# A change to a kernel

A Trainium2 kernel in raw Bass. Each change is traced through the code before it is run; then its result is given, and at the end why.

## The inputs

From the reference program:

~~~python
kernel_name = 'mk_adj_preln_d2_adj_128_09f548'
~~~

The reference program's inputs, by name, type and shape:

~~~text
x: float32 [8, 2048, 128]
adj: float32 [8, 2048, 2048]
nodemask: int32 [8, 2048]
L0_gnn_W: float32 [128, 256]
L0_gnn_b: float32 [128]
L1_gnn_Wr1: float32 [128, 128]
L1_gnn_Wx1: float32 [128, 128]
L1_gnn_b1: float32 [128]
L1_gnn_g1: float32 [128]
L1_gnn_be1: float32 [128]
L1_gnn_Wr2: float32 [128, 128]
L1_gnn_Wx2: float32 [128, 128]
L1_gnn_b2: float32 [128]
L1_gnn_g2: float32 [128]
L1_gnn_be2: float32 [128]
L1_gnn_Wr3: float32 [128, 128]
L1_gnn_Wx3: float32 [128, 128]
L1_gnn_b3: float32 [128]
L1_gnn_g3: float32 [128]
L1_gnn_be3: float32 [128]
L1_gnn_Wl: float32 [384, 128]
L1_gnn_bl: float32 [128]
~~~

## The kernel

This version passes the check below. Parts that the changes do not touch are left out, as marked.

~~~python
from contextlib import ExitStack
import concourse.bass as bass
from concourse import mybir
ALU = mybir.AluOpType
ACT = mybir.ActivationFunctionType
AX = mybir.AxisListType.X
F32 = mybir.dt.float32
BF16 = mybir.dt.bfloat16
F16 = mybir.dt.float16
I32 = mybir.dt.int32
I8 = mybir.dt.int8
U16 = mybir.dt.uint16
P = 128
B = 8
N = 2048
NB = N // P
COLS = B * NB
WORD = 16
WB = P // WORD
WORDS = N // WORD
Q = 4
G = NB // Q
ROUNDS = 5
RING = 2
RANKS = 4
# ... lines 26 to 30 left out
class Chain:
    def __init__(self, engine, sem, base=0):
        self.engine, self.sem, self.base, self.n = engine, sem, base, 0
    def __call__(self, instruction):
        instruction.then_inc(self.sem, 1)
        self.n += 1
        self.engine.wait_ge(self.sem, self.base + self.n)
HEAD = 8
# ... lines 39 to 48 left out
    def sem(name):
        made.append(ctx.enter_context(nc.semaphore(name + tag)))
        return made[-1]
# ... lines 52 to 57 left out
def constants(nc, ctx, nodemask):
    def sb(name, shape, dt):
        return ctx.enter_context(nc.sbuf_tensor(name, shape, dt))
    c = {
# ... lines 62 to 65 left out
        "word_index": sb("word_index", [P, WORDS], F32),
        "bits": sb("bits", [P, WORD, WB], U16),
# ... lines 68 to 70 left out
    with ExitStack() as inner:
        sem = fresh(nc, inner, "_c")
        mask_int = inner.enter_context(nc.sbuf_tensor("mask_int", [COLS, P], I32))
        mask_rows = inner.enter_context(nc.sbuf_tensor("mask_rows", [COLS, P], F32))
# ... lines 75 to 85 left out
        def _(pool):
            link = Chain(pool, filled)
# ... lines 88 to 96 left out
            link(nc.gpsimd.iota(c["word_index"][:], pattern=[[1, WORDS]], base=0, channel_multiplier=0,
                                allow_small_or_imprecise_dtypes=True))
        @block.vector
        def _(dve):
# ... lines 101 to 103 left out
            nc.vector.tensor_copy(c["mask"][:].rearrange("p b j -> p (b j)"),
                                  mask_ps[:, 0:COLS]).then_inc(mask_copied, 1)
            dve.wait_ge(mask_copied, 1)
        @block.tensor
        def _(pe):
            pe.wait_ge(rows_ready, 1)
            pe.wait_ge(filled, 4)
            nc.tensor.transpose(mask_ps[:, 0:COLS], mask_rows[:], c["ident"][:]).then_inc(mask_turned, 1)
    return c
def norm(nc, c, x, h_out):
    with ExitStack() as ctx:
        def sb(name, shape, dt):
            return ctx.enter_context(nc.sbuf_tensor(name + "_norm", shape, dt))
        sem = fresh(nc, ctx, "_norm")
# ... lines 118 to 135 left out
        def _(sp):
            with sp.Fori(0, B // 2) as pair:
                b = pair * 2
# ... lines 139 to 144 left out
        def _(dve):
            with dve.Fori(0, B // 2) as pair:
                b = pair * 2
                for i in range(2):
                    link = Chain(dve, dve_step, (b + i) * 3)
# ... lines 150 to 159 left out
        def _(act):
            act.sem_inc(h_ready, HEAD)
            for i in range(2):
                act.sem_inc(h_stored[i], 1)
            with act.Fori(0, B // 2) as pair:
                b = pair * 2
# ... lines 166 to 177 left out
def dilate(nc, c, adj, h_in, agg_out, col_bits, deg, own):
    with ExitStack() as ctx:
        def sb(name, shape, dt):
            return ctx.enter_context(nc.sbuf_tensor(name + "_dil", shape, dt))
        def ps(name, shape, dt):
            return ctx.enter_context(nc.psum_tensor(name + "_dil", shape, dt))
        sem = fresh(nc, ctx, "_dil")
# ... lines 185 to 192 left out
        rank = [sb(f"rank{i}", [P, N], F16)[:] for i in range(RANKS - 2)] + [t[:].bitcast(F16) for t in gone]
        hot = [sb(f"hot{i}", [P, 3, N], BF16) for i in range(2)]
        index = sb("index", [P, N], F16)
        weight = sb("weight", [P, WB], BF16)
        weight3 = sb("weight3", [P, WORD, WB], F32)
# ... lines 198 to 200 left out
        restart = sb("restart", [P, B, P], BF16)
        chunk = sb("chunk", [P, B, NB], F32)
        chunk_left = sb("chunk_left", [P, B, NB], F32)
        left = sb("left", [P, B], F32)
        outside = sb("outside", [P, B], F32)
        masked = sb("masked", [P, B], F32)
        num = sb("num", [P, B], I32)
        odd = sb("odd", [P, B], I32)
        t0 = sb("t0", [P, B], F32)
        t1 = sb("t1", [P, B], F32)
        half = sb("half", [P, B], F32)
        last = sb("last", [P, B], F32)
        valid = sb("valid", [P, B], F32)
        none = sb("none", [P, B], F32)
        every = sb("every", [P, B], F32)
        spot = sb("spot", [P, 32], F32)
        spot_t = sb("spot_t", [P, 32], F32)
        spot_max = sb("spot_max", [P, 1], F32)
        spots = sb("spots", [1, 4], F32)
        a2 = sb("a2", [P, B, P], BF16)
        vbs = [sb(f"vb{i}", [P, B, P], BF16) for i in range(2)]
        rk = sb("rk", [P, B, P], BF16)
        q1 = sb("q1", [P, B, P], BF16)
        q2 = sb("q2", [P, B, P], BF16)
        rm = sb("rm", [P, B, P], BF16)
        swapped = q2
        turned = sb("turned", [P, B, P], BF16)
        flag = sb("flag", [1, 1], I32)
        bias = sb("bias", [P, 2, B], F32)
        signs = sb("signs", [P, 2, B], F32)
        pos = sb("pos", [P, 2, B], F32)
        pos_i = sb("pos_i", [P, 2, B], I32)
        high = sb("high", [P, 2, B], I32)
# ... lines 234 to 240 stand in the diff
        sum_full = [sem(f"sum_full{i}") for i in range(RING)]
        sum_used = sem("sum_used")
        agg_ready = sem("agg_ready")
        agg_stored = [sem(f"agg_stored{i}") for i in range(2)]
        sign_ready = sem("sign_ready")
        act_step = sem("act_step")
        set_up = sem("set_up")
        weight_ready = sem("weight_ready")
        row_step = sem("row_step")
        joint_step = sem("joint_step")
        rank_ready = sem("rank_ready")
        signs_ready = sem("signs_ready")
        find_step = sem("find_step")
        hot_ready = sem("hot_ready")
        pack_ready = sem("pack_ready")
        bits_ready = sem("bits_ready")
        SET_UP = 11
        ROW_STEPS = 6
        JOINT_STEPS = 17
        FIND_STEPS = 3
        H = B // 2
        block = ctx.enter_context(nc.Block())
        rows = adj.rearrange("b (j p) n -> b j p n", p=P)
        @block.gpsimd
        def _(pool):
            link = Chain(pool, set_up)
            link(nc.gpsimd.iota(index[:], pattern=[[1, N]], base=0, channel_multiplier=0,
                                allow_small_or_imprecise_dtypes=True))
            link(nc.gpsimd.memset(one[:], 1))
            link(nc.gpsimd.memset(turned[:], 0.0))
            link(nc.gpsimd.memset(col_bits[:].rearrange("p b k w -> p (b k w)").bitcast(I32), 0))
            link(nc.gpsimd.memset(below[:], 1.0))
            link(nc.gpsimd.memset(spot[:], 0.0))
# ... lines 274 to 282 left out
        def _(sp):
            def load_half(j, part):
                with sp.Fori(0, H // 2) as pair:
                    b = pair * 2 + part * H
# ... lines 287 to 289 left out
            def load_sums(graph, half_of):
                for turn in range(B // RING):
                    first = half_of * B + turn * RING
# ... lines 293 to 300 left out
            with sp.Fori(0, B - 1) as graph:
                for half_of in range(2):
                    load_half(graph * 2 + half_of, 1)
                    load_half(graph * 2 + half_of + 1, 0)
                    load_sums(graph, half_of)
            load_half(NB - 2, 1)
            load_half(NB - 1, 0)
            load_sums(B - 1, 0)
            load_half(NB - 1, 1)
            load_sums(B - 1, 1)
        @block.scalar
        def _(act):
            act.sem_inc(sign_ready, HEAD)
            act.sem_inc(bits_ready, HEAD)
            act.sem_inc(act_step, HEAD)
            act.sem_inc(signs_ready, HEAD)
            act.sem_inc(agg_ready, HEAD)
            for i in range(2):
                act.sem_inc(agg_stored[i], 1)
            def signs_of(j, part, first=False):
                with act.Fori(0, H // 2) as pair:
                    b = pair * 2 + part * H
                    for i in range(2):
                        u = j * B + b + i
                        act.wait_ge(nat_full[i], j * (B * 8) + b * 8 + 16)
                        if not first:
                            act.wait_ge(row_step, HEAD + (j * B + b - H) * ROW_STEPS + 4)
                        signs_here = sign[:, bass.ds(pair * 2 + i, 1), :].rearrange("p o n -> p (o n)")
                        nc.scalar.activation(signs_here, nat[i][:], ACT.Sign).then_inc(sign_ready, 1)
                        act.wait_ge(sign_ready, HEAD + u + 1)
                        nc.scalar.activation(nat[i][:], signs_here, ACT.Square,
                                             accum_out=deg[:, b + i, bass.ds(j, 1)]).then_inc(act_step, 1)
            def find_and_store(j):
                with act.Fori(0, B // RANKS) as part:
                    b = part * RANKS
# ... lines 336 to 351 stand in the diff
                    i = g % 2
                    act.wait_ge(agg_stored[i], b * 32 + g // 2 * 16 + 1)
                    nc.scalar.copy(agg[i][:], agg_ps[g][:]).then_inc(agg_ready, 1)
                    act.wait_ge(agg_ready, HEAD + b * G + g + 1)
                    act.dma_start(agg_out[b, g], agg[i][:]).then_inc(agg_stored[i], 16)
            signs_of(0, 0, True)
            signs_of(0, 1)
            with act.Fori(0, B - 1) as graph:
                for half_of in range(2):
                    j = graph * 2 + half_of
                    signs_of(j + 1, 0)
                    find_and_store(j)
                    signs_of(j + 1, 1)
                store_sums(graph)
            signs_of(NB - 1, 0)
            find_and_store(NB - 2)
# ... lines 368 to 379 stand in the diff
                if turn % 2 == 0:
                    pe.wait_ge(h_full[turn // 2], b * 32 + half_of * 16 + 16)
                for i in range(RING):
                    pe.wait_ge(sum_full[i], (b * (NB // RING) + half_of * (B // RING) + turn + 1) * 16)
                    for g in range(G):
                        ins = nc.tensor.matmul(agg_ps[g][:], sum_h[turn // 2][:, turn % 2 * RING + i, :],
                                               sum_rows[i][:, g * Q * P:(g + 1) * Q * P],
                                               start=(half_of == 0 and turn == 0 and i == 0),
                                               stop=(half_of == 1 and turn == B // RING - 1 and i == RING - 1))
                    ins.then_inc(sum_used, 1)
            with pe.Fori(0, B) as graph:
                for half_of in range(2):
                    j = graph * 2 + half_of
                    if half_of == 0:
                        pe.wait_ge(agg_ready, HEAD + graph * G)
                    for turn in range(B // RING):
# ... lines 396 to 408 stand in the diff
        @block.vector
        def _(dve):
            flat = "p b m -> p (b m)"
            dve.sem_inc(row_step, HEAD)
            link = Chain(dve, weight_ready)
            dve.wait_ge(set_up, SET_UP)
            link(nc.vector.tensor_tensor(weight3[:], c["ident"][:].rearrange("p (k w) -> p k w", w=WB),
                                         c["bits"][:], ALU.mult))
            with nc.allow_low_precision("powers of two"):
                link(nc.vector.tensor_reduce(weight[:], weight3[:].rearrange("p k w -> p w k"), AX, ALU.add))
            def full_round(link, vb):
                link(nc.vector.tensor_tensor_scan(rk[:].rearrange(flat), restart[:].rearrange(flat),
                                                  vb[:].rearrange(flat), 0.0, ALU.mult, ALU.add))
                link(nc.vector.tensor_tensor(num[:], rk[:, :, P - 1], outside[:], ALU.add))
                nc.vector.scalar_tensor_tensor(valid[:], num[:], 1.0, masked[:], ALU.is_gt, ALU.mult)
                link(nc.vector.tensor_scalar(odd[:], num[:], 1, None, ALU.bitwise_and))
                nc.vector.tensor_tensor(t0[:], num[:], left[:], ALU.subtract)
                nc.vector.scalar_tensor_tensor(every[:], num[:], T_DIL, valid[:], ALU.is_le, ALU.mult)
                nc.vector.tensor_tensor(t1[:], num[:], odd[:], ALU.add)
                link(nc.vector.tensor_scalar(none[:], valid[:], -NONE, NONE, ALU.mult, ALU.add))
                link(nc.vector.scalar_tensor_tensor(last[:], odd[:], NONE, t0[:], ALU.mult, ALU.add))
                nc.vector.scalar_tensor_tensor(half[:], t1[:], 0.5, left[:], ALU.mult, ALU.subtract)
                link(nc.vector.tensor_tensor(last[:], last[:], none[:], ALU.add))
                nc.vector.scalar_tensor_tensor(last[:], every[:], -3 * NONE, last[:], ALU.mult, ALU.add)
                link(nc.vector.tensor_tensor(half[:], half[:], none[:], ALU.add))
                nc.vector.tensor_tensor(q1[:], rk[:], spread(half[:], P), ALU.is_equal)
                link(nc.vector.tensor_tensor(q2[:], rk[:], spread(last[:], P), ALU.is_ge))
                link(nc.vector.tensor_tensor(q1[:], q1[:], q2[:], ALU.max))
                link(nc.vector.tensor_tensor(rm[:], q1[:], vb[:], ALU.mult))
            def turn_rows(link, new):
                link(nc.vector.transpose(swapped[:].rearrange(flat), rm[:].rearrange(flat)))
                for top in range(0, P, 32):
                    for under in range(top, P, 32):
                        ins = nc.vector.tensor_copy(turned[under:under + 32, :, top:top + 32],
                                                    swapped[top:top + 32, :, under:under + 32])
                link(ins)
# ... lines 445 to 447 left out
                                                    new[:].rearrange(flat), ALU.mult, ALU.not_equal,
                                                    accum_out=spot[:, 0:1]))
                link(nc.vector.transpose(spot_t[:], spot[:]))
                link(nc.vector.tensor_reduce(spot_max[:], spot_t[:], AX, ALU.max))
                for quad in range(4):
                    ins = nc.vector.tensor_copy(spots[:, quad:quad + 1], spot_max[32 * quad:32 * quad + 1, :])
                link(ins)
                nc.vector.tensor_reduce(flag[:], spots[:], AX, ALU.max)
                dve.drain()
                return dve.value_load(flag[0:1, 0:1], min_val=0, max_val=P * B)
            def settle(depth):
                def link(ins):
                    dve.drain()
                old, new = vbs[depth % 2], vbs[(depth + 1) % 2]
                if depth < ROUNDS:
                    full_round(link, new)
                    turn_rows(link, old)
                    changed = look(link, new, old)
                    with dve.If(changed > 0):
                        settle(depth + 1)
                else:
                    with dve.Fori(0, P):
                        full_round(link, new)
                        turn_rows(link, new)
            with dve.Fori(0, NB) as j:
                for part in range(2):
                    with dve.Fori(0, H // 2) as pair:
                        b = pair * 2 + part * H
                        count = (j * B + b) * ROW_STEPS + HEAD
                        done = 0
                        def step(ins):
                            nonlocal done
                            ins.then_inc(row_step, 1)
# ... lines 481 to 487 stand in the diff
                                                         c["bits"][:].unsqueeze(1).broadcast_to([P, NB, WORD, WB]),
                                                         ALU.bitwise_and))
                        for i in range(2):
                            dve.wait_ge(sign_ready, HEAD + j * B + b + i + 1)
                            step(nc.vector.tensor_tensor(v[:, b + i, :], sign[:, pair * 2 + i, :], gone[i][:], ALU.is_gt))
                        size = P // 2
                        for i in range(2):
                            v_chunks = v[:, b + i, :].rearrange("p (k m) -> p k m", m=P)
                            step(nc.vector.tensor_tensor(halved[i][:], v_chunks[:, :, 0:size], v_chunks[:, :, size:P], ALU.add))
                        for size in (P // 4, P // 8):
                            for i in range(2):
                                step(nc.vector.tensor_tensor(halved[i][:, :, 0:size], halved[i][:, :, 0:size],
                                                             halved[i][:, :, size:2 * size], ALU.add))
                        for i in range(2):
                            step(nc.vector.tensor_reduce(chunk[:, b + i, :], halved[i][:, :, 0:size], AX, ALU.add))
                        assert done == 2 * ROW_STEPS
                dve.wait_ge(row_step, HEAD + (j + 1) * B * ROW_STEPS)
                link = Chain(dve, joint_step, j * JOINT_STEPS)
                link(nc.vector.tensor_tensor(chunk_left[:], chunk[:], repeat(below[:, j, :], B), ALU.mult))
                nc.vector.tensor_reduce(t0[:], chunk[:], AX, ALU.add)
                link(nc.vector.tensor_reduce(left[:], chunk_left[:], AX, ALU.add))
                nc.vector.tensor_tensor(outside[:], t0[:], chunk[:, :, j], ALU.subtract)
                nc.vector.tensor_scalar(masked[:], c["mask"][:, :, j], 0.0, None, ALU.not_equal)
                link(nc.vector.tensor_tensor(a2[:], v[:, :, bass.ds(j * P, P)], repeat(upper2[:], B), ALU.mult))
                link(nc.vector.tensor_scalar(vbs[0][:], v[:, :, bass.ds(j * P, P)], 1.0, None, ALU.mult))
                full_round(link, vbs[0])
                turn_rows(link, vbs[1])
                assert link.n == JOINT_STEPS
                def loose(ins):
                    dve.drain()
                changed = look(loose, vbs[0], vbs[1])
                with dve.If(changed > 0):
                    settle(0)
                nc.vector.tensor_tensor(vbs[0][:], a2[:], turned[:], ALU.is_gt)
                dve.drain()
                nc.vector.tensor_scalar(v[:, :, bass.ds(j * P, P)], vbs[0][:], 1.0, None, ALU.mult)
                nc.vector.scalar_tensor_tensor(half[:], every[:], NONE, half[:], ALU.mult, ALU.add)
                nc.vector.scalar_tensor_tensor(last[:], every[:], 4 * NONE, last[:], ALU.mult, ALU.add)
                nc.vector.tensor_scalar(t0[:], left[:], -1.0, 0.5, ALU.mult, ALU.add)
                dve.drain()
# ... lines 528 to 544 stand in the diff
                                            ALU.logical_shift_right, ALU.logical_shift_left)
                    nc.vector.tensor_scalar(low[:, :, these], pos_i[:, :, these], WB - 1, None, ALU.bitwise_and)
                    link(nc.vector.tensor_scalar(bit[:, :, these], pos_i[:, :, these], 3, WORD - 1,
                                                 ALU.logical_shift_right, ALU.bitwise_and))
                    link(nc.vector.tensor_tensor(bit[:, :, these], one[:, :, these], bit[:, :, these],
                                                 ALU.logical_shift_left))
                    for t in range(2):
# ... lines 552 to 566 stand in the diff
            return ctx.enter_context(nc.sbuf_tensor(name + "_first", shape, dt))
        sem = fresh(nc, ctx, "_first")
        LOADS = 4
        h = [sb(f"h{i}", [P, Q, P]) for i in range(LOADS)]
        x_in = [sb(f"x_in{i}", [P, Q, P]) for i in range(LOADS)]
        agg = [sb(f"agg{i}", [P, Q, P]) for i in range(LOADS)]
        h_t = [sb(f"h_t{i}", [P, Q, P]) for i in range(2)]
        z = [sb(f"z{i}", [P, Q, P]) for i in range(2)]
        x2 = [sb(f"x2{i}", [P, Q, P]) for i in range(2)]
        centred = [sb(f"centred{i}", [P, Q, P]) for i in range(2)]
        r = [sb(f"r{i}", [P, Q, P]) for i in range(2)]
        waste = [sb(f"waste{i}", [P, P], BF16) for i in range(Q)]
        mean = [sb(f"mean{i}", [P, Q]) for i in range(2)]
        ss = [sb(f"ss{i}", [P, Q]) for i in range(2)]
        root = [sb(f"root{i}", [P, Q]) for i in range(2)]
        inv = [sb(f"inv{i}", [P, Q]) for i in range(2)]
        turn_ps, a_ps, z_ps = ([ctx.enter_context(nc.psum_tensor(f"{name}{i}_first", [P, Q, P], F32))
                                for i in range(2)] for name in ("turn_ps", "a_ps", "z_ps"))
        loaded = [sem(f"loaded{i}") for i in range(LOADS)]
        x2_stored = [sem(f"x2_stored{i}") for i in range(2)]
        r_stored = [sem(f"r_stored{i}") for i in range(2)]
        turn_ready = sem("turn_ready")
        ht_ready = sem("ht_ready")
        products = sem("products")
        emptied = sem("emptied")
        step = sem("step")
        x2_ready = sem("x2_ready")
        centred_ready = sem("centred_ready")
        ss_ready = sem("ss_ready")
        root_ready = sem("root_ready")
        inv_ready = sem("inv_ready")
        r_ready = sem("r_ready")
        block = ctx.enter_context(nc.Block())
        UNITS = 2 * G
# ... lines 601 to 603 left out
        def all_units(engine, unit):
            for n in range(UNITS):
                unit(0, n, True)
            with engine.Fori(1, BODIES) as body:
# ... lines 608 to 612 left out
        def _(sp):
            with sp.Fori(0, BODIES) as body:
# ... lines 615 to 623 left out
        def _(pe):
            with pe.Fori(0, BODIES) as body:
# ... lines 626 to 642 left out
        def _(act):
            act.sem_inc(r_ready, HEAD)
            for i in range(2):
                act.sem_inc(x2_stored[i], 1)
                act.sem_inc(r_stored[i], 1)
# ... lines 648 to 670 left out
            def unit(body, n, first):
                u, i = body * UNITS + n, n % 2
                act.wait_ge(turn_ready, u + 1)
                nc.scalar.copy(h_t[i][:], turn_ps[i][:]).then_inc(ht_ready, 1)
# ... lines 675 to 688 left out
        def _(dve):
            dve.sem_inc(emptied, HEAD)
            dve.sem_inc(x2_ready, HEAD)
            link = Chain(dve, step)
# ... lines 693 to 697 left out
            def unit(body, n, first):
                u, i = body * UNITS + n, n % 2
                b, g = body * 2 + n // G, n % G
                link = Chain(dve, step, 1 + u * 3)
# ... lines 702 to 717 left out
def weights(nc, c, tag, w, prev):
    with ExitStack() as ctx:
        def sb(name, shape, dt=F32):
            return ctx.enter_context(nc.sbuf_tensor(name + tag, shape, dt))
        sem = fresh(nc, ctx, tag)
# ... lines 723 to 791 left out
        def _(dve):
            link = Chain(dve, step)
# ... lines 794 to 826 left out
def layer(nc, c, L, adj, turned_adj, r_in, r_out, k):
    MASK, DEEP = L == 1, L >= 2
    ZW = 2 * P if DEEP else P
    W = Q * P
    with ExitStack() as ctx:
        def sb(name, shape, dt=F32):
            return ctx.enter_context(nc.sbuf_tensor(name + f"_L{L}", shape, dt))
        def ps(name, shape, dt=F32):
            return ctx.enter_context(nc.psum_tensor(name + f"_L{L}", shape, dt))
        sem = fresh(nc, ctx, f"_L{L}")
        HALF = NB // 2
        STAGES = 1 if MASK else 2
        stage = [sb(f"stage{i}", [P, NB, P]) for i in range(STAGES)]
        piece = [sb(f"piece{i}", [P, HALF, W]) for i in range(4)]
        r_t = [sb(f"r_t{i}", [P, W]) for i in range(2)]
        agg = [sb(f"agg{i}", [P, W]) for i in range(2)]
        z = [sb(f"z{i}", [P, Q, P]) for i in range(2)]
        r = [sb(f"r{i}", [P, Q, P]) for i in range(2)]
        waste = [sb(f"waste{i}", [P, P], BF16) for i in range(Q)]
        ss = sb("ss", [P, Q])
        root = sb("root", [P, Q])
        inv = sb("inv", [P, Q])
        r_sq = sb("r_sq", [P, Q, P])
        if MASK:
            nat = [sb(f"nat{i}", [P, N]) for i in range(2 * Q)]
            word1 = sb("word1", [P, WORDS])
            word2 = sb("word2", [P, WORDS])
            words = sb("words", [P, WORDS], U16)
            words2 = sb("words2", [P, WORDS], U16)
            gone = sb("gone", [P, N], U16)
            row_sum = sb("row_sum", [P, Q])
            row_max = sb("row_max", [P, Q])
        if DEEP:
            extra = [sb(f"extra{i}", [P, Q, P]) for i in range(2)]
        turn_ps = ps("turn_ps", [P, W])
        agg_ps = [ps(f"agg_ps{i}", [P, W]) for i in range(1 if MASK else 2)]
        a_ps = ps("a_ps", [P, Q, P])
# ... lines 864 to 870 stand in the diff
        r_stored = [sem(f"r_stored{i}") for i in range(2)]
        half_used = sem("half_used")
        turn_ready = sem("turn_ready")
        rt_ready = sem("rt_ready")
        aggs_ready = sem("aggs_ready")
        a_ready = sem("a_ready")
        z_ready = sem("z_ready")
        mask_ready = sem("mask_ready")
        mask_step = sem("mask_step")
        piece_turned = sem("piece_turned")
        piece_moved = sem("piece_moved")
        dve_step = sem("dve_step")
        end_step = sem("end_step")
        ss_ready = sem("ss_ready")
        root_ready = sem("root_ready")
        inv_ready = sem("inv_ready")
        r_ready = sem("r_ready")
        extra_ready = sem("extra_ready")
        pool_step = sem("pool_step")
        added = sem("added")
        once = sem("once")
        block = ctx.enter_context(nc.Block())
        UNITS = 2 * G
        BODIES = B // 2
        adj_rows = adj.rearrange("b (k p) n -> b k p n", p=P)
        def all_units(engine, unit, tail):
            for n in range(UNITS):
                unit(0, n, True)
            with engine.Fori(1, BODIES) as body:
                for n in range(UNITS):
                    unit(body, n, False)
            tail()
        def back(body, n, by):
            return (body, n - by) if n >= by else (body - 1, n - by + UNITS)
        LAST = BODIES - 1
        @block.sync
        def _(sp):
            with sp.Fori(0, BODIES) as body:
                for n in range(UNITS):
                    u = body * UNITS + n
                    b, g = body * 2 + n // G, n % G
                    if MASK:
                        for q in range(Q):
                            if q == 0:
                                sp.wait_ge(piece_turned, NB * HEAD + (u - 1) * NB)
# ... lines 916 to 923 stand in the diff
                            sp.wait_ge(half_used, 2 * HEAD + 2 * (u - 2) + h + 1)
                            sp.dma_start(piece[i][:], turned_adj[b, g, :, h * HALF:(h + 1) * HALF, :]
                                         ).then_inc(piece_full[i], 16)
        @block.tensor
        def _(pe):
            pe.sem_inc(half_used, 2 * HEAD)
            if MASK:
                pe.sem_inc(piece_turned, NB * HEAD)
            def post_a(body, n):
                u = body * UNITS + n
                pe.wait_ge(aggs_ready, u + 1)
                pe.wait_ge(z_ready, HEAD + u)
                for q in range(Q):
                    ins = nc.tensor.matmul(a_ps[:, q, :], agg[n % 2][:, q * P:(q + 1) * P], k["wA"][:],
                                           start=True, stop=True)
                ins.then_inc(a_ready, 1)
            def post_z(body, n):
                u = body * UNITS + n
                pe.wait_ge(rt_ready, u + 1)
                pe.wait_ge(z_ready, HEAD + u)
                for q in range(Q):
                    nc.tensor.matmul(z_ps[:, q, :], r_t[n % 2][:, q * P:(q + 1) * P], k["wZ"][:, 0:ZW],
                                     start=True, stop=True)
            def unit(body, n, first):
                    u = body * UNITS + n
                    g, s = n % G, n // G % STAGES
# ... lines 950 to 955 stand in the diff
                            pe.wait_ge(piece_moved, HEAD + u * NB + m + 1)
                        ins = nc.tensor.matmul(agg_ps[n % len(agg_ps)][:], stage[s][:, m, :],
                                               piece[i][:, m % HALF, :], start=(m == 0), stop=(m == NB - 1))
# ... lines 959 to 965 stand in the diff
                    if MASK:
                        pe.wait_ge(mask_ready, (u + 1) * Q)
                    for m in range(NB + 2):
                        if MASK and m < NB:
                            pe.wait_ge(piece_moved, HEAD + u * NB + m - 3)
                            for q in range(Q):
                                ins = nc.tensor.transpose(piece_ps[m % 4][:, q * P:(q + 1) * P],
                                                          nat[(n % 2) * Q + q][:, m * P:(m + 1) * P], c["ident"][:])
                            ins.then_inc(piece_turned, 1)
                        if m == 2 and MASK and before:
                            pe.wait_ge(aggs_ready, u)
                        if m >= 2:
                            sum_block(m - 2)
                        if m == 6 and before:
                            if MASK:
                                post_z(*before)
                            post_a(*before)
                        if m == 13 and not MASK:
                            post_z(body, n)
            def tail():
                if MASK:
                    post_z(LAST, UNITS - 1)
                post_a(LAST, UNITS - 1)
            all_units(pe, unit, tail)
        @block.scalar
        def _(act):
            act.sem_inc(r_ready, HEAD)
            for i in range(2):
                act.sem_inc(r_stored[i], 1)
            if MASK:
                act.sem_inc(piece_moved, HEAD)
                for i in range(4):
                    act.sem_inc(piece_stored[i], 1)
# ... lines 999 to 1019 left out
            def unit(body, n, first):
# ... lines 1021 to 1024 left out
                nc.scalar.copy(r_t[n % 2][:], turn_ps[:]).then_inc(rt_ready, 1)
                if MASK:
                    for m in range(NB):
                        i = 2 * (n % 2) + m // HALF
                        if m % HALF == 0:
                            act.wait_ge(piece_stored[i], (body * (UNITS // 2) + n // 2) * 16 + 1)
                        act.wait_ge(piece_turned, NB * HEAD + u * NB + m + 1)
                        nc.scalar.copy(piece[i][:, m % HALF, :], piece_ps[m % 4][:]).then_inc(piece_moved, 1)
                        if m % HALF == HALF - 1:
                            act.wait_ge(piece_moved, HEAD + u * NB + m + 1)
                            h = m // HALF
                            act.dma_start(turned_adj[b, g, :, h * HALF:(h + 1) * HALF, :],
# ... lines 1037 to 1044 left out
                act.wait_ge(half_used, 2 * (HEAD + u + 1))
                nc.scalar.copy(agg[n % 2][:], agg_ps[n % len(agg_ps)][:]).then_inc(aggs_ready, 1)
# ... lines 1047 to 1058 left out
        def _(dve):
            dve.sem_inc(z_ready, HEAD)
            def post_z(body, n):
                u, i = body * UNITS + n, n % 2
                b, g = body * 2 + n // G, n % G
                link = Chain(dve, dve_step, u * 2)
# ... lines 1065 to 1090 left out
            def unit(body, n, first):
# ... lines 1092 to 1095 left out
                    if MASK:
                        PER = 5 * Q + 2
                        link = Chain(dve, mask_step, u * PER)
                        for q in range(Q):
# ... lines 1100 to 1102 left out
                            nc.vector.tensor_scalar(word1[:], c["word_index"][:], own(0), own(1), ALU.is_equal, ALU.mult)
                            link(nc.vector.tensor_scalar(word2[:], c["word_index"][:], own(2), own(3), ALU.is_equal, ALU.mult))
                            link(nc.vector.scalar_tensor_tensor(words[:], word1[:], own(4), word2[:], ALU.add, ALU.add))
                            link(nc.vector.tensor_tensor(words2[:], words[:], k["col_bits"][:, b, m, :], ALU.bitwise_or))
                            link(nc.vector.tensor_tensor(
                                gone[:].rearrange("p (k o w) -> p k o w", o=WORD, w=WB),
                                words2[:].rearrange("p (k w) -> p k w", w=WB).unsqueeze(2).broadcast_to([P, NB, WORD, WB]),
                                c["bits"][:].unsqueeze(1).broadcast_to([P, NB, WORD, WB]), ALU.bitwise_and))
                            dve.wait_ge(nat_full[i], (body * (UNITS // 2) + n // 2 + 1) * 16)
                            link(nc.vector.scalar_tensor_tensor(nat[i][:], gone[:], 0.0, nat[i][:], ALU.is_equal, ALU.mult,
                                                                accum_out=row_sum[:, q:q + 1]))
                            nc.vector.sem_inc(mask_ready, 1)
# ... lines 1115 to 1135 left out
        def _(pool):
            pool.sem_inc(added, HEAD)
            link = Chain(pool, once)
            for s in k["sums"]:
                link(nc.gpsimd.memset(s[:], 0.0))
            with pool.Fori(0, BODIES) as body:
                for n in range(UNITS):
# ... lines 1143 to 1145 left out
                    link = Chain(pool, pool_step, u * (3 if DEEP else 2))
# ... lines 1147 to 1156 left out
                    pool.sem_inc(added, 1)
def finish(nc, c, r_in, k, out):
    with ExitStack() as ctx:
        def sb(name, shape, dt=F32):
            return ctx.enter_context(nc.sbuf_tensor(name + "_fin", shape, dt))
        sem = fresh(nc, ctx, "_fin")
# ... lines 1163 to 1183 left out
        def _(sp):
            with sp.Fori(0, B) as b:
                for g in range(G):
                    sp.wait_ge(out_ready, HEAD + b * G + g - G + 1)
                    sp.dma_start(r[g][:], r_in[b, :, g * Q:(g + 1) * Q, :]).then_inc(loaded[g], 16)
                    sp.dma_start(x2[g][:], k["x2"][b, :, g * Q:(g + 1) * Q, :]).then_inc(loaded[g], 16)
        @block.tensor
        def _(pe):
# ... lines 1192 to 1209 left out
            with pe.Fori(1, B) as b:
# ... lines 1211 to 1215 left out
        def _(act):
            for i in range(2):
                act.sem_inc(stored[i], 1)
            def move(b, g):
                act.wait_ge(turn_ready, b * G + g + 1)
                nc.scalar.copy(r_t[g % 2][:], turn_ps[g % 2][:]).then_inc(rt_ready, 1)
# ... lines 1222 to 1228 left out
            with act.Fori(1, B) as b:
# ... lines 1230 to 1236 left out
        def _(pool):
            nc.gpsimd.tensor_tensor(mask2[:], c["mask"][:], c["mask"][:], ALU.mult).then_inc(mask_made, 1)
            with pool.Fori(0, B) as b:
                for g in range(G):
                    u, i = b * G + g, g % 2
                    link = Chain(pool, pool_step, u * 2)
# ... lines 1243 to 1247 left out
                    pool.sem_inc(rest_ready, 1)
        @block.vector
        def _(dve):
            dve.sem_inc(out_ready, HEAD)
            with dve.Fori(0, B) as b:
                for g in range(G):
                    u, i = b * G + g, g % 2
                    link = Chain(dve, dve_step, u * 2)
# ... lines 1256 to 1263 left out
def build(nc, a, out):
# ... lines 1265 to 1267 left out
    with ExitStack() as ctx:
        def sb(name, shape, dt=F32):
            return ctx.enter_context(nc.sbuf_tensor(name, shape, dt))
# ... lines 1271 to 1284 left out
        with ExitStack() as early:
            k["col_bits"] = early.enter_context(nc.sbuf_tensor("col_bits", [P, B, NB, WORDS], U16))
            k["own"] = early.enter_context(nc.sbuf_tensor("own", [P, 5, B, NB], F32))
            norm(nc, c, a["x"], h[0])
            dilate(nc, c, a["adj"], h[0], k["agg"], k["col_bits"], k["deg"], k["own"])
# ... lines 1290 to 1319 left out
~~~

## The check

Each version is built for the chip and then run in the instruction-level simulator with its race detector on. The run must end, and the outputs must be finite and agree with the reference within bounds. A version can fail by a data race, a semaphore race, a deadlock, NaN or inf, wrong values, a read of memory that it has not written, or a refusal by the build. The simulator fills memory that was never written with NaN and refuses most reads of bytes that still belong to an earlier tile.

## Change 1, to the kernel above

~~~diff
--- before.py
+++ after.py
@@ -234,7 +234,7 @@
         low = sb("low", [P, 2, B], I32)
         bit = sb("bit", [P, 2, B], I32)
         one = sb("one", [P, 2, B], I32)
-        pack_ps = [ps(f"pack_ps{i}", [P, 512], F32) for i in range(2)]
+        pack_ps = ps("pack_ps", [P, B, WORDS], F32)
         agg_ps = [ps(f"agg_ps{g}", [P, Q * P], F32) for g in range(G)]
         nat_full = [sem(f"nat_full{i}") for i in range(2)]
         h_full = [sem(f"h_full{i}") for i in range(2)]
@@ -336,16 +336,16 @@
                     for i in range(RANKS):
                         act.wait_ge(rank_ready, j * B + b + i + 1)
                         for t in range(2):
-                            act.wait_ge(signs_ready, HEAD + (j * B + b + i) * 2 + t)
+                            act.wait_ge(signs_ready, HEAD + (j * B + b + i) * 2 + t - 1)
                             nc.scalar.activation((waste[:], rank[i])[t], rank[i], ACT.Sign,
                                                  bias=bias[:, t, bass.ds(b + i, 1)],
                                                  accum_out=signs[:, t, bass.ds(b + i, 1)]).then_inc(signs_ready, 1)
                 with act.Fori(0, B // 2) as pair:
                     b = pair * 2
-                    for i in range(2):
-                        act.wait_ge(pack_ready, HEAD + j * B + b + i + 1)
-                        nc.scalar.copy(col_bits[:, b + i, :, bass.ds(j * WB, WB)],
-                                       pack_ps[i][:, 0:WORDS].rearrange("p (k w) -> p k w", w=WB)).then_inc(bits_ready, 1)
+                    act.wait_ge(pack_ready, j * B + b + 2)
+                    nc.scalar.copy(col_bits[:, bass.ds(b, 2), :, bass.ds(j * WB, WB)],
+                                   pack_ps[:, bass.ds(b, 2), :].rearrange("p b (k w) -> p b k w", w=WB)
+                                   ).then_inc(bits_ready, 1)
             def store_sums(b):
                 act.wait_ge(sum_used, HEAD + (b + 1) * NB)
                 for g in range(G):
@@ -368,12 +368,11 @@
             signs_of(NB - 1, 1)
             find_and_store(NB - 1)
             store_sums(B - 1)
-            act.wait_ge(bits_ready, HEAD + COLS)
+            act.wait_ge(bits_ready, HEAD + COLS // 2)
             for i in range(2):
                 act.wait_ge(agg_stored[i], B * G // 2 * 16 + 1)
         @block.tensor
         def _(pe):
-            pe.sem_inc(pack_ready, HEAD)
             pe.sem_inc(sum_used, HEAD)
             pe.wait_ge(weight_ready, 2)
             def sum_half(b, half_of, turn):
@@ -396,13 +395,14 @@
                         sum_half(graph, half_of, turn)
                     with pe.Fori(0, B // 2) as pair:
                         b = pair * 2
+                        pe.wait_ge(bits_ready, HEAD + j * H + pair - H + 1)
                         for i in range(2):
                             u = j * B + b + i
                             pe.wait_ge(hot_ready, u + 1)
-                            pe.wait_ge(bits_ready, HEAD + u - 1)
+                            pack_here = pack_ps[:, bass.ds(b + i, 1), :].rearrange("p o w -> p (o w)")
                             for k in range(NB):
                                 for t in range(3):
-                                    ins = nc.tensor.matmul(pack_ps[i][:, k * WB:(k + 1) * WB],
+                                    ins = nc.tensor.matmul(pack_here[:, k * WB:(k + 1) * WB],
                                                            hot[i][:, t, k * P:(k + 1) * P],
                                                            weight[:], start=(t == 0), stop=(t == 2))
                             ins.then_inc(pack_ready, 1)
@@ -481,7 +481,8 @@
                             done += 1
                             dve.wait_ge(row_step, count + done - 1)
                         for i in range(2):
-                            dve.wait_ge(bits_ready, j * B + b + i + 1)
+                            if i == 0:
+                                dve.wait_ge(bits_ready, HEAD - H + j * H + pair + part * (H // 2) + 1)
                             words = col_bits[:, b + i, j, :].rearrange("p (k w) -> p k w", w=WB).unsqueeze(2)
                             step(nc.vector.tensor_tensor(gone[i][:].rearrange("p (k o w) -> p k o w", o=WORD, w=WB),
                                                          words.broadcast_to([P, NB, WORD, WB]),
@@ -528,17 +529,15 @@
                 nc.vector.tensor_tensor(bias[:, 0, :], t0[:], half[:], ALU.subtract)
                 nc.vector.tensor_tensor(bias[:, 1, :], t0[:], last[:], ALU.subtract)
                 nc.vector.tensor_scalar(own[:, 4, :, j], every[:], float(2 ** WORD - 1), None, ALU.mult)
-                with dve.Fori(0, B // RANKS) as part:
-                    b = part * RANKS
-                    for i in range(RANKS):
-                        dve.wait_ge(signs_ready, HEAD + (j * B + b + i - RANKS + 1) * 2)
-                        nc.vector.tensor_tensor_scan(rank[i], v[:, b + i, :], v[:, b + i, :], 0.0,
+                def count(b):
+                    for i in range(b, b + 2):
+                        dve.wait_ge(signs_ready, HEAD + (j * B + i - RANKS + 1) * 2)
+                        nc.vector.tensor_tensor_scan(rank[i % RANKS], v[:, i, :], v[:, i, :], 0.0,
                                                      ALU.add, ALU.max).then_inc(rank_ready, 1)
-                for half_of in range(2):
-                    b0 = half_of * H
-                    these = slice(b0, b0 + H)
-                    link = Chain(dve, find_step, (j * 2 + half_of) * FIND_STEPS)
-                    dve.wait_ge(signs_ready, HEAD + (j * B + b0 + H) * 2)
+                def find(b):
+                    these = slice(b, b + 2)
+                    link = Chain(dve, find_step, j * (B // 2 * FIND_STEPS) + b // 2 * FIND_STEPS)
+                    dve.wait_ge(signs_ready, HEAD + (j * B + b + 2) * 2)
                     nc.vector.tensor_scalar(pos[:, :, these], signs[:, :, these], -0.5, N / 2, ALU.mult, ALU.add)
                     link(nc.vector.tensor_scalar(pos_i[:, :, these], signs[:, :, these], -0.5, N / 2, ALU.mult, ALU.add))
                     nc.vector.tensor_scalar(high[:, :, these], pos_i[:, :, these], 7, 3,
@@ -552,15 +551,22 @@
                         nc.vector.tensor_tensor(own[:, 2 * t, these, j], high[:, t, these], low[:, t, these], ALU.add)
                         nc.vector.tensor_copy(own[:, 2 * t + 1, these, j], bit[:, t, these])
                     assert link.n == FIND_STEPS
-                    with dve.Fori(0, H // 2) as pair:
-                        b = pair * 2 + b0
-                        for i in range(2):
-                            dve.wait_ge(pack_ready, HEAD + j * B + b + i - 1)
-                            for t in range(2):
-                                nc.vector.tensor_scalar(hot[i][:, t, :], index[:], pos[:, t, bass.ds(b + i, 1)],
-                                                        None, ALU.is_equal)
-                            nc.vector.tensor_scalar(hot[i][:, 2, :], v[:, b + i, :], every[:, bass.ds(b + i, 1)],
-                                                    None, ALU.mult).then_inc(hot_ready, 1)
+                    for i in range(2):
+                        if b:
+                            dve.wait_ge(pack_ready, j * B + b + i - 1)
+                        for t in range(2):
+                            nc.vector.tensor_scalar(hot[i][:, t, :], index[:], pos[:, t, b + i:b + i + 1],
+                                                    None, ALU.is_equal)
+                        nc.vector.tensor_scalar(hot[i][:, 2, :], v[:, b + i, :], every[:, b + i:b + i + 1],
+                                                None, ALU.mult).then_inc(hot_ready, 1)
+                count(0)
+                count(2)
+                find(0)
+                count(4)
+                find(2)
+                count(6)
+                find(4)
+                find(6)
 def first_layer(nc, c, h_in, h_out, k):
     with ExitStack() as ctx:
         def sb(name, shape, dt=F32):
@@ -864,7 +870,7 @@
         z_ps = ps("z_ps", [P, Q, ZW])
         if MASK:
             piece_ps = [ps(f"piece_ps{i}", [P, W]) for i in range(4)]
-        stage_full = [sem(f"stage_full{i}") for i in range(2)]
+        stage_full = [[sem(f"stage_full{i}{h}") for h in range(2)] for i in range(STAGES)]
         piece_full = [sem(f"piece_full{i}") for i in range(4)]
         piece_stored = [sem(f"piece_stored{i}") for i in range(4)]
         nat_full = [sem(f"nat_full{i}") for i in range(2 * Q)]
@@ -916,8 +922,10 @@
                             i = (n % 2) * Q + q
                             sp.dma_start(nat[i][:], adj_rows[b, g * Q + q]).then_inc(nat_full[i], 16)
                     if g == 0:
-                        sp.wait_ge(half_used, 2 * (HEAD + u - (STAGES - 1) * G))
-                        sp.dma_start(stage[n // G % STAGES][:], r_in[b]).then_inc(stage_full[n // G % STAGES], 16)
+                        for h in range(2):
+                            sp.wait_ge(half_used, 2 * (HEAD + u - (STAGES - 1) * G) - 1 + h)
+                            s, these = n // G % STAGES, slice(h * HALF, (h + 1) * HALF)
+                            sp.dma_start(stage[s][:, these, :], r_in[b, :, these, :]).then_inc(stage_full[s][h], 16)
                     if DEEP:
                         for h in range(2):
                             i = 2 * (n % 2) + h
@@ -950,6 +958,8 @@
                     before = None if first and n == 0 else back(body, n, 1)
                     def sum_block(m):
                         i = 2 * (n % 2) + m // HALF
+                        if g == 0 and m == HALF:
+                            pe.wait_ge(stage_full[s][1], (body * (2 // STAGES) + (n // G) // STAGES + 1) * 16)
                         if m % HALF == 0 and not MASK:
                             pe.wait_ge(piece_full[i], (body * (UNITS // 2) + n // 2 + 1) * 16)
                         if MASK:
@@ -959,7 +969,7 @@
                         if m % HALF == HALF - 1:
                             ins.then_inc(half_used, 1)
                     if g == 0:
-                        pe.wait_ge(stage_full[s], (body * (2 // STAGES) + (n // G) // STAGES + 1) * 16)
+                        pe.wait_ge(stage_full[s][0], (body * (2 // STAGES) + (n // G) // STAGES + 1) * 16)
                     for q in range(Q):
                         ins = nc.tensor.transpose(turn_ps[:, q * P:(q + 1) * P], stage[s][:, g * Q + q, :], c["ident"][:])
                     ins.then_inc(turn_ready, 1)
~~~

### Trace

1. The hunks in order.
- `pack_ps`: two [P,512] F32 tensors become one [P,8,128] F32 tensor.
- ACT sign pass: the `signs_ready` wait drops by 1.
- ACT pack copy: one per pair, one `bits_ready` increment per pair, and the wait is `pack_ready >= j*B+b+2`.
- Final `bits_ready` wait is HEAD+64, and PE's HEAD increment of `pack_ready` goes.
- PE pack: the wait moves to the pair level, and the output is `pack_here` at a dynamic index.
- DVE row phase: one `bits_ready` wait per pair.
- DVE rank and hot work: split into `count(b)` and `find(b)` over pairs.
- `layer`: `stage_full` is per half, with two DMAs and two waits.

2. Semaphore totals of `bits_ready`. ACT adds 1 per pair: H=4 per j, 16 j, 64 in all. `HEAD + COLS // 2` = 8+64 matches. The DVE wait at part 0, pair 0, j=0 is 8-4+0+0+0+1 = 5, met by HEAD. At j=1, pair 0 it is 9, which is copy (0, pair 0). At j=15, part 1, pair 1 it is 8-4+60+1+2+1 = 68 = 8+60, all of j=14. The `if i == 0` wait covers both graphs, since one copy writes both.

3. PE's wait is `HEAD+j*H+pair-H+1`. At j=0, pair 0 it is 5. At j=1, pair 0 it is 9; at j=1, pair 3 it is 12; at j=15, pair 3 it is 68. Each names copy (j-1, pair), the previous reader of the same columns of `pack_ps`. The byte-level reuse is ordered.

4. Are the hot buffers protected without the b=0 wait? `hot[i]` at b=2 waits `pack_ready >= j*B+1+i`, the pack of graph i. At b=6 it waits j*B+5+i, the pack of graph 4+i. At b=0 there is no wait, but the row phase of j has already waited for `bits_ready >= 8+4j`, meaning all copies of j-1. Those copies waited for `pack_ready >= j*B`. So graphs 6 and 7 are packed, and this closes. ACT's wait at j=0, b=0 is 2, with no HEAD left in the semaphore, which is right.

5. Rank ring. `count(4)` writes `rank[0]` after `signs_ready >= HEAD+(j*B+1)*2`, both passes of graph 0. `count(6)` for i=7 waits for graph 3. Ranks 2 and 3 alias `gone`; the next row phase writes `gone` only after `find(6)` waited for HEAD+(j*B+8)*2. The counts hold.

6. Deadlock? DVE does ranks 0-3, waits for signs 0-1, ranks 4-5, then waits in `find(2)` for the pack of graph 0. PE needs its sum blocks first; at half 0 these wait for `agg_ready` from `store_sums(graph-1)`. ACT issues that store before `find_and_store(2*graph)`, so it does not depend on the new DVE order at j = 2*graph. PE's wait on copies names j-1. No cycle appears in the printed lines; the lines inside `load_sums` are left out.

7. Names in DVE. `count` is an expression of the loop values during the row loop and becomes a function later in the same body; `step` is called only while it is that expression. `find` assigns its own `link`. Its base is j*12 + b//2*3 with 3 links, so the last base in a j is 9 and the next j starts at 12. `pos[:, t, b + i:b + i + 1]` is [P,1], a legal pointer scalar.

8. ACT sign waits. For graph n, t=1 now waits for HEAD+2n, which does not include the t=0 pass. t=0 reads `rank[i]` and t=1 writes `rank[i]` in place. ScalarE is a strict FIFO by the Trainium skill's PSUM page, and the later write trails the earlier read of the same elements at the same rate. Completion is not stated by that rule, so a small suspicion stays. `waste` is rewritten by (n+1, t=0), which waits HEAD+2n+1, so (n, t=0) is complete. The accumulator columns differ.

9. Copy operands: output [P,2,16,8] U16 in SBUF, input [P,2,16,8] F32 in PSUM, three free dimensions. The input crosses a bank only between graphs 3 and 4, and pairs are (0,1), (2,3), (4,5), (6,7), so no copy straddles a bank. Size is 8*128*4 = 4096 B, two banks as before, beside four for `agg_ps`. Each matmul writes 8 columns inside one bank.

10. Which accesses share a bank now? A graph takes 512 B, so graphs 0-3 lie in one 2 KiB bank and graphs 4-7 in the next. Before, PE wrote `pack_ps[i]` only after the copy of u-2, the last user of that bank, and ACT then read the other bank. Now take j=0. PE packs graphs 0 and 1, and `pack_ready` is 2. ACT may run the copy of pair 0, reading bank 0. PE's wait for pair 1 is 8-4+1+1 = 6, already met. `hot_ready >= 3` comes from `find(2)`, which needs `pack_ready >= 1` and signs 2-3, neither of which names the copy of pair 0. So PE writes graph 2 in bank 0 with nothing ordering it against ACT's read of graphs 0-1 in bank 0, on the same partitions.

11. Does another line close it? ACT issues all 16 sign passes of j before its copies. That places the copy late, but leaves no edge from the copy to PE's pair 1 or from PE's pair 1 to the copy: the copy waits only for `pack_ready >= 2`. Pairs 2 and 3 repeat this in the second bank: `find(6)` waits for signs 7, and then PE's graph 6 and ACT's copy of pair 2 are free of each other. The columns are disjoint, so values survive on a byte view. The Trainium skill's PSUM page says two engines on one bank and quadrant collide even at disjoint columns and that guarding must be by bank. In time the copies of pairs 0-2 may well run while DVE still builds `hot` for graph 6, so an actual overlap is not certain.

12. Accumulation bits: `start=(t == 0)` clears the bank's bits, not data, and each 3-matmul group closes before the next on PE. No sum is lost.

13. Stage halves. At g=0, h=0 the wait is 2*(HEAD+u-(STAGES-1)*G)-1. For MASK at u=4 it is 23, the first half of unit 3; unit 3's transposes of blocks 12-15 precede it and are in the second half anyway. h=1 waits for 24, all of unit 3. For two stages, u=8 gives 23 and 24, unit 3, the last user of stage 0. Reads: transposes of g=0 take blocks 0-3 after `stage_full[s][0]`; `sum_block(8)` waits for `[s][1]`; later units follow in PE order. Each half has its own semaphore, so the DMAs cannot fill each other's count.

14. Weighing. Counts, deadlock, names and stage halves close. What is left is the unordered PE write against the ACT read inside one PSUM bank, present at every j, plus the weaker in-place overlap on `rank[i]`. The bank pair is met first as a fault if the checker judges by bank; if it judges by bytes or by real overlap, the version would probably pass. The forecast leans to a data race of the bank-conflict kind.

Verdict before the run: it fails with a data race (chance of passing: 45 in 100).

### Result

The version failed with a data race.

~~~text
PsumBankConflict: PSUM bank conflict (core 0): Activation READ(pack_ps_dil) and the earlier PE WRITE(pack_ps_dil) both use PSUM bank 0, partitions 0-31, and nothing orders them: the earlier instruction is PE instruction #225 and engine Activation is only synchronized with PE instructions through #129.
Prior Instruction I-2559 :  PE Matmult out=[dt.float32@pack_ps_dil_set:R[PE_tmp_2555][[1024, 128], [1, 8]]] in=[dt.bfloat16@weight_dil_set:[[8, 128], [1, 8]], dt.bfloat16@hot1_dil_set+6016:[[6144, 128], [1, 128]]] start_tensor_calc=False stop_tensor_calc=True tile_size=(128, 128) tile_position=(0, 0)  update:S[pack_ready_dil]++1
Current Instruction I-1237 : ACT TensorCopy out=[dt.uint16@col_bits_set:R[Activation_tmp_1250][[16384, 128], [128, 32], [1, 8]]] in=[dt.float32@pack_ps_dil_set:R[Activation_tmp_1242][[1024, 128], [1, 256]]]  update:S[bits_ready_dil]++1
~~~

## Trying a fix

Step 10 found this. PE #225 ends graph 3 (`hot1`, offset 6016 is t=2, k=15); Activation, synchronized through #129, the end of graph 1, reads pair 0 in bank 0. PE must wait for every earlier pair's copy; one changed wait keeps the batched copies.

~~~diff
--- before.py
+++ after.py
@@ -396,5 +396,5 @@
                     with pe.Fori(0, B // 2) as pair:
                         b = pair * 2
-                        pe.wait_ge(bits_ready, HEAD + j * H + pair - H + 1)
+                        pe.wait_ge(bits_ready, HEAD + j * H + pair)
                         for i in range(2):
                             u = j * B + b + i
~~~

At j=0, pair 1 the wait becomes 9, the copy of pair 0; pair 3 waits for pair 2's copy. The risk is deadlock: copies follow all sign passes. Yet `count(6)` precedes `find(4)`, the first DVE wait on pair 1's pack, so every rank can be supplied. Pair 0 needs only copies of j-1. The in-place sign passes of j=0 precede the reported copy and raised nothing. A hidden later fault remains possible. Chance of passing: 86 in 100.

The patched version passed the check.

The run confirms that one changed PE wait removes the conflict and does not deadlock; the patched version was not run on a chip. The patch cures the fault, but "every earlier pair's copy" is more than needed: pair 2 uses the other bank, yet now waits for pair 1's copy, which gives up that overlap. The batched copies stay. The lowered `signs_ready` wait and the stage halves passed only together with the rest.

## Why change 1 failed

The rule comes from the message and the Trainium skill's PSUM page: disjoint columns of one bank and quadrant still collide, without arbitration. Before the change each `pack_ps[i]` had its own bank, and PE's wait named the copy two graphs back, the last reader of that bank. A chip is exposed whenever the accesses overlap; whether they do is not run.

The trace in hindsight. Steps 10 and 11 decided it. The result settles step 14's doubt: the check judges by bank and by ordering, not by bytes or actual overlap. Step 8's suspicion, the in-place pass on `rank[i]` with the wait lowered by 1, is still in the patched version, so the check accepts it; that settles nothing about the chip. The "may well run" timing in step 11 is a guess, not run. Step 6 left the unseen lines of `load_sums` open; the patched version completes with the same DVE order.

To carry over. When separate PSUM tensors are merged into one indexed tensor, work out which indices share a 2 KiB bank, and check that accesses by two different engines to one bank and quadrant, reads and writes alike, are ordered, even at disjoint columns.
